# A change to a kernel

A Trainium2 kernel in raw Bass. Each change is traced through the code before it is run; then its result is given, and at the end why.

## The inputs

From the reference program:

~~~python
kernel_name = 'mk_macaron_d1_jaxref_r8_aa1f4d'
~~~

The reference program's inputs, by name, type and shape:

~~~text
L0_attn_x: float32 [4, 512, 256]
L0_attn_W_in: float32 [256, 256]
L0_attn_W_out: float32 [256, 256]
L0_attn_log_A: float32 [32, 8]
L0_attn_W_dt: float32 [32, 256]
L0_attn_b_dt: float32 [32]
L0_ffn_gate_w: float32 [16, 256]
L0_ffn_gate_b: float32 [16]
L0_ffn_w1_shared: float32 [256, 176]
L0_ffn_w2_shared: float32 [176, 256]
L0_ffn_w3_shared: float32 [256, 176]
L0_ffn_w1_routed: float32 [16, 256, 176]
L0_ffn_w2_routed: float32 [16, 176, 256]
L0_ffn_w3_routed: float32 [16, 256, 176]
~~~

## The kernel

This version passes the check below. Parts that the changes do not touch are left out, as marked.

~~~python
import concourse.bass as bass
from concourse import mybir
from contextlib import ExitStack
import numpy as np
B, T, D = 4, 512, 256
H = 176
NE, TOPK = 16, 4
HEADS = 32
P = 128
N = B * T
NT = N // P
DC = D // P
# ... lines 13 to 36 left out
SHARED_BEHIND = (0, 5, 13, 21, 32)
MEASURED = 7
SCALED = ((0, 4), (4, 8), (8, EARLY_TILES))
TABLE_AFTER = 76
SH_BEFORE, SH_ENDS, SH_LAST = 1, 12, NT
HID_AHEAD = 6
SUMS_AFTER = {12: (0, 1), 13: (2, 3), 14: (4, 5, 6, 7)}
CHAIN_HIGHS = {1: (6, 7, 8, 9), 5: (10,), 8: (11,)}
PICK_HIGHS = {0: 12, 2: 13, 4: 14, 6: 15}
LATE_AFTER = (6, 8, 10, 12)
ROUTED = ((0, NT - 3), (NT - 3, NT))
LAST_SILU = NT - 4
X_GROUPS = ((0, 4), (4, 8), (8, NT))
EPS = 1e-5
ROUND = float(2 ** 23 * P)
W13 = DC * 2 * H
W2C = 2 * D
WE = W13 + W2C
GS = 2 * H + NE
WSH = DC * GS + W2C
# ... lines 57 to 63 stand in the diff
MW = 3 * DC * D
UP_AGAIN = [sum(e >= MAMBA_E for e in u) for u in (DVE_UP, POOL_UP)]
SET_SIGMOID, SET_SQRT, SET_LN_EXP, SET_SILU = 2, 3, 6, 18
C_ID, C_TOK, C_IE, C_SEG, C_ONE, C_GB, C_MB = 0, 128, 144, 160, 176, 177, 193
NCST = C_MB + 4
H_TRI, H_ONE, H_I4 = 0, 128, 256
H_EV = H_I4 + TOPK * P
NHCST = H_EV + 2
def build(nc, x_d, w13r_d, w2r_d, w13s_d, w2s_d, wm_d, cst_d, hcst_d, out_d):
    f32, f32r, f16, i32, u32 = (mybir.dt.float32, mybir.dt.float32r, mybir.dt.float16,
                                mybir.dt.int32, mybir.dt.uint32)
    ALU = mybir.AluOpType
    ACT = mybir.ActivationFunctionType
    AX = mybir.AxisListType
    ds = bass.ds
    ctx = ExitStack()
    with ctx:
        def sb(name, shape, dt=f32):
            return ctx.enter_context(nc.sbuf_tensor(name, shape, dt))
        def sem(name):
# ... lines 84 to 89 left out
        w_routed = sb("w_routed", [P, NE, 2, WE], f32r)
        w_shared = sb("w_shared", [P, 2, WSH], f32r)
# ... lines 92 to 95 left out
        stage = [sb("stage0", [P, WSH]), sb("stage1", [P, WE])]
        xres = sb("xres", [P, NT, D])
        r_base = -(-nc.sbuf_base // 32) * 32
        ring_r = sb("ring_r", [P, 2048], f32r)
        raw_ring = nc.alloc_sbuf_tensor_at("raw_ring", [P, 2048], f32, offset=r_base)
        ring_f = sb("ring_f", [P, 2048])
        ring_x = sb("ring_x", [P, 1024], f32r)
        xT = [[ring[:, (b * 2 + h) * 256:(b * 2 + h + 1) * 256] for h in range(2)] for ring in (ring_r, ring_x) for b in range(2)]
        hT = [[ring_r[:, 1024 + (b * 2 + h) * 256:1024 + (b * 2 + h + 1) * 256] for h in range(2)] for b in range(2)]
        ring_g = sb("ring_g", [P, (XG - UN) * D])
        xg = [ring_f[:, k * D:(k + 1) * D] for k in range(UN)] + [ring_g[:, k * D:(k + 1) * D] for k in range(XG - UN)]
        hid = [ring_f[:, 1024 + b * 2 * P:1024 + (b + 1) * 2 * P] for b in range(2)]
        up = [stage[1][:, 512 + b * H:512 + (b + 1) * H] for b in range(2)]
        yb = [ring_f[:, 1536 + b * D:1536 + (b + 1) * D] for b in range(2)]
        ring_h = ring_f[:, :].bitcast(f16)
        oh = ring_h[:, 2048:3072].rearrange("p (t k e) -> p t k e", t=NT, k=TOPK)
        prod = ring_f[:, 0:1024].rearrange("p (t k e) -> p t k e", t=NT, k=TOPK)
# ... lines 113 to 116 left out
                          [picks[b].rearrange("p (s k) -> p s k", k=TOPK) for b in (0, 2, 4)])
        pickB, pickS = ([picks[b].rearrange("p (k s) -> p k s", k=TOPK) for b in (h, h + 2, 4 + h)] for h in range(2))
        cst = sb("cst", [P, NCST])
        hcst = sb("hcst", [P, NHCST], f16)
        ident = cst[:, C_ID:C_ID + P]
        w2_shared = raw_shared[0:HC, 1, DC * GS:WSH]
        i4 = hcst[:, H_I4:H_EV].rearrange("p (s k) -> p s k", k=TOPK)
        hTe = [raw_ring[0:HC, b * 256:(b + 1) * 256] for b in range(3)]
        sh_out = [raw_ring[:, 768 + b * D:768 + (b + 1) * D] for b in range(4)]
        hTs = [raw_ring[0:HC, b * 512:(b + 1) * 512] for b in range(4)]
        lg = sb("lg", [P, NT, NE])
        lg_room = lg[:, :, :].rearrange("p t e -> p (t e)")
        stats = lg_room[:, 0:NT * 6].rearrange("p (t s) -> p t s", s=6)
        mv = lg_room[:, NT * 6:NT * 8].rearrange("p (t s) -> p t s", s=2)
        veps = lg_room[:, NT * 8:NT * 9]
        ntmp = lg_room[:, NT * 9:NT * 10]
        rstd = sb("rstd", [P, NT])
        nmr = sb("nmr", [P, NT])
        rt = [stage[0], stage[1]]
        si = sb("si", [P, NT * TOPK], i32)
# ... lines 137 to 142 stand in the diff
        r1 = lambda a, b: rt[1][:, a:b]
        te = r0(1104, 1104 + NT_TE)[0:1, :].bitcast(i32)
        lohi = r0(1040, 1104).bitcast(f16)
        v8 = r0(0, 128).rearrange("p (t k) -> p t k", k=8)
        i8 = r0(128, 256).bitcast(u32).rearrange("p (t k) -> p t k", k=8)
        wsum = r0(320, 336)
        rawlg = r1(0, 256)
        by_expert = lambda a: a.rearrange("p (e t) -> p e t", e=NE)
        in_order = lambda a: a.rearrange("p (e t) -> p t e", e=NE)
        by_block = lambda a: a.rearrange("p (t e) -> p t e", e=NE)
        segments, rank = r1(0, 256), r1(0, 256)
        step_up, taken = ring_f[:, 0:256], ring_f[:, 0:256]
        whole_pad = ring_f[:, 0:NE * (NT + 1)].rearrange("p (e t) -> p e t", e=NE)
        counted, nth, waiting = ring_f[:, 272:528], ring_f[:, 272:528], ring_f[:, 0:256]
        current = ring_f[:, 528:528 + NE * NT + 1]
        teq = r1(1128, 1128 + NT_TE).bitcast(f16).rearrange("p (h s) -> p h s", h=2)
        m_w = [stage[0][:, 0:512], stage[0][:, 512:1024], stage[1][:, 0:512]]
        m_xT = [mroom[:, b * 512:(b + 1) * 512] for b in range(2)]
        m_xp = mroom[:, 1024:1536]
        m_xn = [mroom[:, 1536 + b * 512:2048 + b * 512].rearrange("p (t d) -> p t d", t=MT) for b in range(2)]
        m_y = [mroom[:, 2560 + b * 512:3072 + b * 512] for b in range(2)]
        early_rows = [r1(0, D), r1(D, 2 * D), r1(864, 864 + D), lg_room[:, 0:D],
                      raw_shared[:, 0, DC * GS:DC * GS + D], raw_shared[:, 0, DC * GS + D:WSH]]
        cg = [mroom[:, 3584 + b * TOPK * D:3584 + (b + 1) * TOPK * D].rearrange("p (k d) -> p k d", k=TOPK) for b in range(LATE)]
        shared_rows = [r0(b * D, (b + 1) * D) for b in range(4)]
        early_stats = r1(1120, 1192).rearrange("p (t s) -> p t s", s=6)
        early_mv = r1(1192, 1216).rearrange("p (t s) -> p t s", s=2)
        early_veps, early_tmp = hid_room[:, 512:512 + EARLY_TILES], hid_room[:, 528:528 + EARLY_TILES]
        cgl = [mroom[:, b * TOPK * D:(b + 1) * TOPK * D].rearrange("p (k d) -> p k d", k=TOPK) for b in range(LATE)]
        hidb = [r0(b * H, (b + 1) * H) for b in range(HID_AHEAD)]
        hidb += [mroom[:, 8 * TOPK * D + b * H:8 * TOPK * D + (b + 1) * H] for b in range(8)]
        xT4 = [[ring_r[:, (b * 2 + h) * 256:(b * 2 + h + 1) * 256] for h in range(2)] for b in range(4)]
        late = [w_routed[:, g, 0, :].bitcast(f32) for g in range(MAMBA_E, NE)]
        xn = [[late[(t // 4 + 2 * f) % 4][:, t % 4 * D:(t % 4 + 1) * D] for t in range(NT)] for f in range(2)]
        hidk = ([r1(256, 256 + H)] + [r1(512 + b * H, 512 + (b + 1) * H) for b in range(3)]
                + [r0(336 + b * H, 336 + (b + 1) * H) for b in range(4)]
                + [raw_shared[:, 0, DC * GS + b * H:DC * GS + (b + 1) * H] for b in range(2)]
# ... lines 180 to 186 stand in the diff
        q_xT, q_xp, q_z, q_y = [pb[3], pb[0]], [pb[4], pb[5], pb[2]], [pb[6], pb[1]], pb[7]
        p_xT, p_h, p_hT, p_y = pb[0:2], pb[2:4], pb[4:6], pb[6:8]
        p_xA, p_hA = pb[0:2] + pb[6:8], pb[2:6]
        p_slot = pb[1][:, 0:256]
        p_if4, p_rw = pb[1][:, 0:64], pb[1][:, 64:80]
        p_first, p_base = pb[1][:, 0:256], pb[1][:, 0:256]
        p_up, p_mine, p_diag = pb[1][:, 256:512], pb[1][:, 256:512], pb[1][:, 256:512]
        p_past, p_begun = pb[0][:, 0:NT * NE], pb[0][:, NT * NE:2 * NT * NE]
        p_new, p_place, p_place_tile = p_begun, pb[0][:, 256:258], pb[0][:, 258:260]
        p_sig = [pb[0][:, 0:ROUTED[0][1] * NE], pb[1][:, 128:128 + (NT - ROUTED[1][0]) * NE]]
        p_slotf, p_si, p_loi, p_hii = (pb[0][:, k * 64:(k + 1) * 64] for k in range(4))
        p_si, p_loi, p_hii = p_si.bitcast(i32), p_loi.bitcast(i32), p_hii.bitcast(i32)
        p_lohi = pb[0][:, 128:256].bitcast(i32)
        p_pre, p_tot, p_tok, p_te = (pb[0][:, 0:NT * NE], pb[0][:, NT * NE:2 * NT * NE], pb[1][:, 0:NS],
                                     pb[1][0:1, 128:128 + NT_TE])
        s_cst = sem("constants_loaded")
        s_hcst = sem("half_constants_loaded")
        s_x = [sem(f"x_loaded{i}") for i in range(4)]
        s_wsh = sem("shared_up_loaded")
# ... lines 206 to 246 left out
        s_yw = [sem(f"y_written{b}") for b in range(2)]
        s_sig = sem("sigmoid_ready")
        s_mem = sem("members_ready")
        s_cum = sem("counts_ready")
        s_pk = sem("picks_ready")
        s_pkb = sem("pick_tiles_ready")
        s_pka = sem("pick_slots_ready")
        s_pkd = sem("picks_used")
        s_te = sem("tile_ends_ready")
        s_ted = sem("tile_experts_summed")
        s_rt = sem("tile_experts_ready")
        s_ti = sem("token_indices_ready")
        s_cg = [sem(f"late_rows_gathered{b}") for b in range(LATE_WHOLE)]
        s_ct = [[sem(f"last_rows_gathered{b}_{q}") for q in range(TOPK)] for b in range(LATE - LATE_WHOLE)]
        s_sf = sem("shared_added_first")
        s_cd = sem("combined")
        s_er = [sem(f"early_row_fetched{r}") for r in range(ROWS)]
        s_ea = sem("early_added")
        s_wo = sem("mamba_out_loaded")
        s_dv = sem("dve_chain")
# ... lines 267 to 273 stand in the diff
            return e - NHD + 1 if f == 0 else NE - NHD + e - MAMBA_E + 1
        def combined_before(f, t):
            return TOPK * (f * LATE + max(0, t - EARLY_TILES))
        def combined_to(f, t):
            pair = t // 2
            if tile_by_tile(f, pair):
                return combined_before(f, t + 1)
            return combined_before(f, 2 * pair) + 2 * (TOPK - 1) + t % 2 + 1
        def gathered(f, t, q):
            i = t - EARLY_TILES
            return (s_cg[i], 16 * TOPK * (f + 1)) if i < LATE_WHOLE else (s_ct[i - LATE_WHOLE][q], 16 * (f + 1))
        def scaled(c):
            early = EARLY_TILES // MT
            return c // 2 + 1 if c < early else c - early + 1 + len(SCALED)
        def tiles_before(t):
            return min(NS, 4 * (t + 1) + NE - 1)
        def written(f, b, n):
            return 16 * (f * tiles_of(b, 2) + (n - b + 1) // 2)
        def early_after(n):
            return max(4 * (n // TOPK) + EARLY_FIRST, EARLY_FIRST + 7 * n // 5)
# ... lines 294 to 308 left out
        def part(c, q, u=None):
            w = P * len(tiles(c))
            return slice(q * w, (q + 1) * w) if u is None else slice(q * w + u * P, q * w + (u + 1) * P)
        def whole(c):
            return slice(0, DC * P * len(tiles(c)))
        def at_end(stage, g):
            return lambda c: stage(g) if c == NMC - 1 else None
        def staggered(stages):
            for s in range(NMC + M_LAG):
                for lag, stage_of in stages:
                    if 0 <= s - lag < NMC:
                        stage_of(s - lag)
# ... lines 321 to 339 left out
        def _(sp):
            x_v = x_d.rearrange("(t p) d -> p t d", p=P)
            for q in range(4):
                sp.dma_start(xres[:, 4 * q:4 * q + 4, :], x_v[:, 4 * q:4 * q + 4, :]).then_inc(s_x[q], 16)
                if q == 0:
                    sp.dma_start(cst[:, :], cst_d).then_inc(s_cst, 16)
                    sp.dma_start(raw_shared[:, 1, 0:DC * GS], w13s_d).then_inc(s_wsh, 16)
            sp.dma_start(w2_shared, w2s_d).then_inc(s_wsd, 16)
            sp.dma_start(hcst[:, :], hcst_d).then_inc(s_hcst, 16)
            def load_experts(g):
                e = slice(2 * g, 2 * g + 2)
                sp.dma_start(raw_routed[g][:, :, 1, 0:W13], w13r_d[e].rearrange("e p c -> p e c")).then_inc(s_we[g], 16)
                sp.dma_start(raw_routed[g][:, :, 1, W13:WE], w2r_d[e].rearrange("e p c -> p e c")
                             ).then_inc(s_we[g], 16)
            def load_late(e):
                lo = raw_routed[e // 2][:, e % 2, 1, :]
                sp.dma_start(lo[:, 0:W13], w13r_d[e]).then_inc(s_wf[e - MAMBA_E], 16)
                sp.dma_start(lo[:, W13:WE], w2r_d[e]).then_inc(s_wf[e - MAMBA_E], 16)
            def xn_out(f, t):
                sp.wait_ge(s_xn, f * NT + t + 1)
                sp.dma_start(xn_dram[t * P:(t + 1) * P, :], xn[f][t]).then_inc(s_xw[t // 4], 16)
            def y_out(f, i, c):
                j = i * UN + c
                sp.wait_ge(s_yo, f * NS + j + 1)
                sp.dma_start(ys_dram[ds(j * P, P), :], yb[c % 2]).then_inc(s_yw[c % 2], 16)
            def hid_out(f, t):
                sp.wait_ge(s_m, f * STEPS + t + 1)
                sp.dma_start(hid_dram[t * P:(t + 1) * P, :], hidk[t]).then_inc(s_hw[t // 4], 16)
            def shared_out(t):
                sp.wait_ge(s_eo, t + 1)
                sp.dma_start(sh_dram[t * P:(t + 1) * P, :], sh_out[t % 4]).then_inc(s_sw[t % 4], 16)
            def shared_in(t):
                if t >= 4:
                    sp.wait_ge(s_sf, t - 3)
                sp.dma_start(shared_rows[t % 4], sh_dram[t * P:(t + 1) * P, :]).then_inc(s_cs[t % 4], 16)
            def hid_in(t):
                if t >= len(hidb):
                    sp.wait_ge(s_st, (t - len(hidb)) // 2 + 1)
                sp.dma_start(hidb[t % len(hidb)], hid_dram[t * P:(t + 1) * P, :]).then_inc(s_hl[t // 2], 16)
            for g in range(MAMBA_E // 2):
                load_experts(g)
            for f in range(2):
                if f == 1:
                    sp.wait_ge(m_s["res"], NMC)
# ... lines 384 to 397 left out
                if f == 1:
                    for g in range(NG):
                        sp.wait_ge(s_hw[g], group(0))
                    sp.wait_ge(s_rt, 2)
                    for t in range(HID_AHEAD):
                        hid_in(t)
                else:
                    sp.wait_ge(s_et, NT)
                    sp.wait_ge(s_rt, 1)
                    for b in range(4):
                        sp.wait_ge(s_sw[b], 16 * (NT // 4))
# ... lines 409 to 413 left out
                    sp.wait_ge(s_sf, NT)
                    sp.dma_start(stage[0][:, 0:1024], wm_d[:, 0:1024]).then_inc(s_wm, 16)
                with sp.Fori(1 if f else SHARED_BEHIND[-1] // UN, NS // UN) as i:
# ... lines 417 to 420 left out
                if f == 0:
                    sp.wait_ge(s_ea, EARLY)
                    sp.dma_start(stage[1][:, 0:512], wm_d[:, 1024:MW]).then_inc(s_wo, 16)
# ... lines 424 to 426 left out
            for t in range(NT):
                sp.wait_ge(s_sa, t // 2 + 1)
                if t >= EARLY_TILES:
                    sp.wait_ge(s_cd, combined_to(1, t))
                sp.dma_start(o_v[:, t:t + 1, :], xres[:, t:t + 1, :]).then_inc(s_out, 16)
            sp.wait_ge(s_out, 16 * NT)
        @block.gpsimd
        def _(pool):
# ... lines 435 to 445 left out
            def norm(f, t):
# ... lines 447 to 449 left out
                if f == 1:
# ... lines 451 to 453 left out
                    if t == NT // 2:
                        pool.wait_ge(m_s["res"], NMC)
                pool.tensor_scalar(xn[f][t], xres[:, t, :], rstd[:, t:t + 1], nmr[:, t:t + 1], ALU.mult, ALU.add
# ... lines 457 to 463 left out
            def fetch_early(f, n):
                t, q = divmod(n, TOPK)
                if q == 0:
                    for b in range(2):
                        pool.wait_ge(s_yw[b], written(f, b, tiles_before(t)))
                if n >= ROWS:
                    pool.wait_ge(s_ea, f * EARLY + n - ROWS + 1)
                pool.indirect_dma_start(early_rows[n % ROWS], None, ys_dram[0:tiles_before(t) * P, :],
                                        bass.IndirectOffsetOnAxis(ap=si[:, n:n + 1], axis=0)
                                        ).then_inc(s_er[n % ROWS], 16)
            def combine(f, t):
                for b in range(2):
                    pool.wait_ge(s_yw[b], written(f, b, tiles_before(t)))
                for q in range(TOPK):
                    n = t * TOPK + q
                    room = (cgl if f else cg)[t - EARLY_TILES]
                    pool.indirect_dma_start(room[:, q, :], None, ys_dram[0:tiles_before(t) * P, :],
                                            bass.IndirectOffsetOnAxis(ap=si[:, n:n + 1], axis=0)
                                            ).then_inc(gathered(f, t, q)[0], 16)
            def normalise(c):
                pool.wait_ge(m_s["scale"], scaled(c))
                pool.wait_ge(m_s["xt"], c - 1)
                for q, t in enumerate(tiles(c)):
                    last = pool.tensor_scalar(m_xn[c % 2][:, q, :], xres[:, t, :], rstd[:, t:t + 1], nmr[:, t:t + 1],
                                              ALU.mult, ALU.add)
                last.then_inc(m_s["xn"], 1)
            for f in range(2):
                for t in range(NT):
                    norm(f, t)
                for e in range(0 if f == 0 else MAMBA_E, NE):
                    low_expert(f, e)
                pool.wait_ge(s_ti, f + 1)
                for g in range(NG):
                    pool.wait_ge(s_xw[g], group(f))
                for j in range(NS):
                    gather(f, j)
                    for n in range(EARLY):
                        if early_after(n) == j:
                            fetch_early(f, n)
                for n in range(EARLY):
                    if n >= IN_LOOP:
                        fetch_early(f, n)
                pool.wait_ge(s_y, (f + 1) * NS)
                for t in range(EARLY_TILES, NT):
                    combine(f, t)
                for c in range(NMC - POOL_CHUNKS if f == 0 else NMC, NMC):
                    normalise(c)
        @block.scalar
        def _(act):
# ... lines 513 to 515 left out
            def high_up(f, e):
# ... lines 517 to 523 left out
                act.activation(w_routed[:, e, 0, 0:W13], raw_routed[e // 2][:, e % 2, 1, 0:W13], ACT.Copy)
            def high_down(e):
                act.activation(w_routed[:, e, 0, W13:WE], raw_routed[e // 2][:, e % 2, 1, W13:WE], ACT.Copy
# ... lines 527 to 533 left out
            def act_x(base):
                def stage(i, c):
                    n, b = base + i * UN + c, c % 2
                    act.wait_ge(s_xt, n + 1)
                    act.activation(xT[c % 4][0], p_xT[b][:, 0:DC * P], ACT.Copy).then_inc(s_xhi, 1)
                return stage
            def act_ht(f):
                def stage(i, c):
# ... lines 542 to 545 left out
                    act.activation(hT[b][0], p_hT[b][:, 0:2 * P], ACT.Copy).then_inc(s_hhi, 1)
                return stage
            def act_first(f, base):
                def stage(i, c):
                    n, b = i * UN + c, c % 2
                    act.wait_ge(s_h, base + n + 1)
                    act.activation(up[b], p_h[b][:, H:2 * H], ACT.Copy).then_inc(s_a, 1)
                return stage
            def act_slot_out(f):
                def stage(i, c):
                    b = c % 2
                    act.wait_ge(s_y, f * NS + i * UN + c + 1)
                    if not (isinstance(i, int) and i * UN + c < 2):
                        act.wait_ge(s_yw[b], 16 * (f * tiles_of(b, 2) + i * (UN // 2) + c // 2))
                    act.activation(yb[b], p_y[b][:, 0:D], ACT.Copy).then_inc(s_yo, 1)
                return stage
            def early_root(g):
# ... lines 563 to 566 left out
                act.activation(rstd[:, tt], rstd[:, tt], ACT.Exp, scale=-0.5).then_inc(m_s["r0"], 1)
# ... lines 568 to 578 left out
            def xs_high(f, t):
# ... lines 580 to 582 left out
                act.activation(xT4[t % 4][0], p_xA[t % 4][:, 0:DC * P], ACT.Copy).then_inc(s_xhi, 1)
# ... lines 584 to 586 left out
            def logits(f, t):
                act.wait_ge(s_h, f * STEPS + t + 1)
                act.activation(rawlg[:, t * NE:(t + 1) * NE], p_hA[t % 4][:, 2 * H:GS], ACT.Copy).then_inc(s_lg, 1)
# ... lines 590 to 593 left out
            def copy_early(n):
# ... lines 595 to 597 left out
                act.activation(hTe[n % 3], turned(n)[0:HC, 0:2 * P], ACT.Copy).then_inc(s_eh, 1)
            def evict_early(t):
# ... lines 600 to 602 left out
                act.activation(sh_out[t % 4], p_yE[t % 2][:, 0:D], ACT.Copy, scale=0.5).then_inc(s_eo, 1)
# ... lines 604 to 608 left out
            def copy_hidden(pair):
# ... lines 610 to 612 left out
                act.activation(hTs[pair % 4], p_hS[pair % 2][0:HC, :], ACT.Copy).then_inc(s_hs, 1)
            def scale_pick(f, t):
# ... lines 615 to 618 left out
                act.activation(pickS[t % 3], slots, ACT.Copy, scale=cst[:, C_TOK + t:C_TOK + t + 1]
                               ).then_inc(s_pk, 1)
            table(SET_SQRT)
            for f in range(2):
                base = f * STEPS
                for t in range(NT):
                    if f == 0 and t == 0:
                        deviation(0, slice(0, 4))
                        act.wait_ge(s_wsh, 16)
                        act.activation(w_shared[:, 0, 0:DC * GS], raw_shared[:, 1, 0:DC * GS], ACT.Copy
# ... lines 629 to 633 left out
                    if f == 1 and t == 2:
                        next_root(1)
# ... lines 636 to 665 left out
                    for n in steps_in_picks(t) if f == 0 else ():
                        shared_step(n)
                if f == 0:
                    for n in range(SH_LAST, NT + 1):
                        shared_step(n)
                    evict_early(NT - 1)
                base += NT
                if f == 1:
                    for g in range(NG):
                        act.wait_ge(s_hw[g], group(0))
                else:
                    for b in range(4):
                        act.wait_ge(s_sw[b], 16 * (NT // 4))
                pipeline(act, NS, [(LAG_H + 1, act_first(f, base)), (LAG_T + 1, act_ht(f)), (LAG_X, act_x(base)),
                                   (LAG_H + 1, act_silu(base)), (LAG_Y + 1, act_slot_out(f)), (LAG_Y + 1, act_roots(f))],
                         looped=EARLY_FIRST)
                for pair in range(NT // 2 if f else 0):
                    copy_hidden(pair)
                if f == 0:
# ... lines 685 to 691 stand in the diff
                        if c < EARLY_TILES // MT:
                            return
                        tt = slice(*CHUNKS[c])
                        act.wait_ge(m_s["var"], scaled(c))
                        act.activation(rstd[:, tt], veps[:, tt], ACT.Ln).then_inc(m_s["ln"], 1)
                        act.wait_ge(m_s["ln"], scaled(c))
                        act.activation(rstd[:, tt], rstd[:, tt], ACT.Exp, scale=-0.5).then_inc(m_s["r0"], 1)
                    def next_root(g):
                        tt = slice(*NEXT[g])
                        act.wait_ge(m_s["var2"], g + 1)
                        act.activation(rstd[:, tt], veps[:, tt], ACT.Ln).then_inc(m_s["ln2"], 1)
                        act.wait_ge(m_s["ln2"], g + 1)
                        act.activation(rstd[:, tt], rstd[:, tt], ACT.Exp, scale=-0.5).then_inc(m_s["r02"], 1)
                    def normalise(c):
                        if c >= NMC - POOL_CHUNKS:
                            return
                        act.wait_ge(m_s["scale"], scaled(c))
                        if c >= 2:
                            act.wait_ge(m_s["xt"], c - 1)
                        for q, t in enumerate(tiles(c)):
                            last = act.activation(m_xn[c % 2][:, q, :], xres[:, t, :], ACT.Identity,
                                                  bias=nmr[:, t:t + 1], scale=rstd[:, t:t + 1])
                        last.then_inc(m_s["xn"], 1)
                    def x_in(c):
                        act.wait_ge(m_s["xt"], c + 1)
                        if c >= 2:
                            act.wait_ge(m_s["xp"], c - 1)
                        act.activation(m_xT[c % 2][:, whole(c)], q_xT[c % 2][:, whole(c)], ACT.Copy).then_inc(m_s["xin"], 1)
                    def xp_in(c):
                        act.wait_ge(m_s["xp"], c + 1)
                        if c >= 1:
                            act.wait_ge(m_s["z"], c)
                        act.activation(m_xp[:, whole(c)], q_xp[c % 3][:, whole(c)], ACT.Copy).then_inc(m_s["xps"], 1)
# ... lines 725 to 739 stand in the diff
                        act.activation(m_t[b][:, whole(c)], m_t[b][:, whole(c)], ACT.Exp, scale=-1.0).then_inc(m_s["exp"], 1)
# ... lines 741 to 753 stand in the diff
            def link(ins):
                chain[0] += 1
                ins.then_inc(s_dv, 1)
                dve.wait_ge(s_dv, chain[0])
            def mark(ins):
                chain[0] += 1
                ins.then_inc(s_dv, 1)
                return chain[0]
            def statistics(t):
                return dve.bn_stats(stats[:, t, :], xres[:, t, :])
            def variances(first, end):
                for t in range(first, end):
                    last = dve.bn_aggr(mv[:, t, :], stats[:, t, :])
                link(last)
                dve.tensor_scalar(rstd[:, first:end], mv[:, first:end, 1], EPS, None, ALU.add).then_inc(s_ln, 1)
            def scales(n, first, end):
                tt = slice(first, end)
                dve.wait_ge(s_sd, n + 1)
                link(dve.reciprocal(rstd[:, tt], rstd[:, tt]))
                dve.scalar_tensor_tensor(nmr[:, tt], mv[:, tt, 0], -1.0, rstd[:, tt], ALU.mult, ALU.mult
                                         ).then_inc(s_nm, 1)
            def dve_x(base):
                def stage(i, c):
                    b = c % 4
                    dve.wait_ge(s_xhi, base + i * UN + c + 1)
                    dve.tensor_tensor(xT[b][1], p_xT[c % 2][:, 0:DC * P], xT[b][0].bitcast(f32),
# ... lines 780 to 796 left out
            def xs_low(f, t):
                dve.wait_ge(s_xhi, f * STEPS + t + 1)
                dve.tensor_tensor(xT4[t % 4][1], p_xA[t % 4][:, 0:DC * P], xT4[t % 4][0].bitcast(f32), ALU.subtract
# ... lines 800 to 816 left out
            def route_members(f):
# ... lines 818 to 820 left out
                for n, (first, end) in enumerate(ROUTED):
                    dve.wait_ge(s_sig, 2 * f + n + 1)
                    link(dve.tensor_tensor(lg[:, first:end, :], p_sig[n].rearrange("p (t e) -> p t e", e=NE),
                                           cst[:, C_GB:C_GB + NE].unsqueeze(1).broadcast_to((P, end - first, NE)), ALU.add))
# ... lines 825 to 831 left out
                ie = cst[:, C_IE:C_IE + NE]
# ... lines 833 to 837 left out
            def route_weights(f):
                v4 = v8[:, :, 0:TOPK]
                link(dve.tensor_reduce(wsum, v4, AX.X, ALU.add))
# ... lines 841 to 843 left out
            def route_slots(f):
                ones = cst[:, C_ONE:C_ONE + 1].broadcast_to((P, NT * NE))
# ... lines 846 to 851 left out
                link(dve.tensor_tensor_scan(counted, segments, p_tot, 0.0, ALU.mult, ALU.add))
                dve.tensor_tensor(p_first, counted, p_tot, ALU.subtract)
                link(dve.tensor_scalar(p_up, counted, P / 2 - 0.5, ROUND, ALU.add, ALU.add))
# ... lines 855 to 858 left out
                link(dve.tensor_tensor_scan(nth, ones, p_begun, 0.0, ALU.mult, ALU.add))
                dve.tensor_scalar(by_expert(waiting), p_begun.rearrange("p (t e) -> p e t", e=NE), 0.0, None, ALU.is_equal)
                link(dve.tensor_tensor(by_block(p_past), by_block(p_pre), in_order(rank), ALU.add))
# ... lines 862 to 864 left out
                link(dve.tensor_tensor_scan(current[:, 1:NE * NT + 1], waiting, p_mine, 0.0, ALU.mult, ALU.add))
# ... lines 866 to 868 left out
                dve.tensor_tensor(by_block(p_base), by_block(p_past), last_tile, ALU.add)
                link(dve.tensor_tensor(by_block(step_up), by_block(p_new), last_tile, ALU.subtract))
                dve.tensor_reduce(p_place, p_diag.rearrange("p (h s) -> p h s", h=2), AX.X, ALU.add)
                link(dve.scalar_tensor_tensor(taken, p_past, 0.0, step_up, ALU.is_ge, ALU.mult))
                dve.tensor_scalar(p_place_tile, p_place, 1.0 / P, -1.0, ALU.mult, ALU.add)
                sl = p_slot.rearrange("p (t e) -> p t e", e=NE)
                link(dve.tensor_tensor(p_slot, p_base, taken, ALU.add))
# ... lines 876 to 878 left out
                link(dve.tensor_reduce(p_slotf, prod.rearrange("p t k e -> p (t k) e"), AX.X, ALU.add))
# ... lines 880 to 917 left out
            def row_added(f, n):
# ... lines 919 to 924 left out
                dve.scalar_tensor_tensor(xres[:, t, :], early_rows[r], wk[:, n:n + 1], xres[:, t, :],
                                         ALU.mult, ALU.add).then_inc(s_ea, 1)
# ... lines 927 to 929 left out
            def spread(g):
# ... lines 931 to 934 left out
                dve.tensor_scalar(early_veps[:, tt], early_mv[:, tt, 1], EPS, None, ALU.add).then_inc(m_s["var"], 1)
            def shared_rows_first(f):
                def stage(i, c):
# ... lines 938 to 942 left out
                    dve.tensor_tensor(xres[:, t, :], xres[:, t, :], shared_rows[b], ALU.add).then_inc(s_sf, 1)
# ... lines 944 to 953 left out
            def add(f, t, q, wait):
# ... lines 955 to 959 left out
                dve.scalar_tensor_tensor(xres[:, t, :], rows[:, q, :], wk[:, n:n + 1], xres[:, t, :],
                                         ALU.mult, ALU.add).then_inc(s_cd, 1)
            def combine_first(pair, halves):
                if tile_by_tile(0, pair):
                    for b in halves:
                        t = 2 * pair + b
                        for q in range(TOPK):
                            add(0, t, q, combined_before(0, t) + q if q else None)
                    return
                done = combined_before(0, 2 * pair)
                for q in range(TOPK):
                    for b in range(2):
                        add(0, 2 * pair + b, q, done + 2 * q + b - 1 if q else None)
            def shared_sum(pair):
# ... lines 974 to 977 left out
                dve.scalar_tensor_tensor(xp, p_yS[pair % 4][:, :], 0.5, xp, ALU.mult, ALU.add).then_inc(s_sa, 1)
            def combine_last(t):
                if t == NT - 1:
                    dve.wait_ge(s_sa, NT // 2)
                for q in range(TOPK):
                    add(1, t, q, combined_before(1, t) + q if q else None)
# ... lines 984 to 986 left out
            def newton_on(n, r, v, w, mean, shift, ready, count, done):
# ... lines 988 to 994 left out
                elif n == 2:
                    newton[0] = mark(dve.tensor_scalar(w, w, -0.5, 1.5, ALU.mult, ALU.add))
                elif n == 3:
                    newton[0] = mark(dve.tensor_tensor(r, r, w, ALU.mult))
                else:
                    dve.scalar_tensor_tensor(shift, mean, -1.0, r, ALU.mult, ALU.mult).then_inc(done, 1)
            def newton_step(n, tt, ready, count, done):
                newton_on(n, rstd[:, tt], veps[:, tt], ntmp[:, tt], mv[:, tt, 0], nmr[:, tt], ready, count, done)
            def early_newton(n, g):
                tt = slice(*SCALED[g])
                newton_on(n, rstd[:, tt], early_veps[:, tt], early_tmp[:, tt], early_mv[:, tt, 0], nmr[:, tt],
                          m_s["r0"], g + 1, m_s["scale"])
# ... lines 1007 to 1011 left out
            def shared_up():
                dve.wait_ge(s_shi, 1)
                up = slice(0, DC * GS)
                dve.tensor_tensor(w_shared[:, 1, up], raw_shared[:, 1, up], w_shared[:, 0, up].bitcast(f32),
                                  ALU.subtract).then_inc(s_slo, 1)
            for f in range(2):
# ... lines 1018 to 1069 left out
                else:
# ... lines 1071 to 1075 left out
                    def combined(c):
                        if c < EARLY_TILES // MT:
                            return
                        combine_first(tiles(c)[0] // 2, [t % 2 for t in tiles(c)])
                        dve.wait_ge(s_cd, combined_to(0, tiles(c)[-1]))
                        for t in tiles(c):
                            last = statistics(t)
                        link(last)
                        for t in tiles(c):
                            last = dve.bn_aggr(mv[:, t, :], stats[:, t, :])
                        link(last)
                        tt = slice(*CHUNKS[c])
                        dve.tensor_scalar(veps[:, tt], mv[:, tt, 1], EPS, None, ALU.add).then_inc(m_s["var"], 1)
                    def own_step(n):
                        def stage_of(c):
                            if c in (1, 3):
                                early_newton(n, c // 2 + 1)
                            if c >= EARLY_TILES // MT:
                                newton_step(n, slice(*CHUNKS[c]), m_s["r0"], scaled(c), m_s["scale"])
                        return stage_of
                    def next_step(n):
                        return lambda g: newton_step(n, slice(*NEXT[g]), m_s["r02"], g + 1, m_s["scale2"])
# ... lines 1098 to 1105 stand in the diff
                            dve.wait_ge(m_s["y"], c - 1)
                        if tiles(c)[0] * P % T:
                            dve.wait_ge(m_s["scan"], c)
                        for q in range(DC):
                            qs = part(c, q)
                            end = part(c - 1, q).stop if c else 1
                            first = m_y[(c - 1) % 2][:, end - 1:end]
                            last = dve.tensor_tensor_scan(m_y[c % 2][:, qs], m_t[c % 2][:, qs], q_xp[c % 3][:, qs],
                                                          first if tiles(c)[0] * P % T else 0.0, ALU.mult, ALU.add)
                        last.then_inc(m_s["scan"], 1)
                    def residual(c):
                        dve.wait_ge(m_s["y"], c + 1)
                        n = len(tiles(c))
                        xr = xres[:, slice(*CHUNKS[c]), :]
                        dve.tensor_tensor(xr, xr, q_y[:, 0:n * D].rearrange("p (t d) -> p t d", t=n), ALU.add
                                          ).then_inc(m_s["res"], 1)
                    def next_statistics(c):
                        dve.wait_ge(m_s["res"], c + 1)
                        for t in tiles(c):
                            last = statistics(t)
                        if c >= NMC - 3:
                            link(last)
                    def next_variances(g):
# ... lines 1129 to 1132 left out
                        dve.tensor_scalar(veps[:, tt], mv[:, tt, 1], EPS, None, ALU.add).then_inc(m_s["var2"], 1)
# ... lines 1134 to 1136 left out
                    staggered([(3, softplus), (1, own[0]), (4, residual), (1, own[1]), (1, own[2]), (1, own[3]),
                               (1, own[4]), (3, scan), (0, combined), (4, next_statistics),
                               (2, at_end(next_variances, 0)), (3, at_end(next_scales, 0)),
                               (4, at_end(next_variances, 1))])
        @block.tensor
        def _(pe):
# ... lines 1143 to 1154 left out
            def pe_x(f, base):
                def stage(i, c):
                    b, k = c % 2, c % XG
                    pe.wait_ge(s_g[k], 16 * (f * tiles_of(k, XG) + i * (PE_UN // XG) + c // XG + 1))
                    pe.wait_ge(s_xlo, base + i * PE_UN + c - 1)
                    for q in range(DC):
# ... lines 1161 to 1163 left out
            def pe_hidden(base):
                def stage(i, c):
# ... lines 1166 to 1171 left out
                    mm3(p_h[b][:, 0:2 * H], [(hi[:, q * P:(q + 1) * P], lo[:, q * P:(q + 1) * P],
                                              w(P, 0, q * 2 * H, 2 * H), w(P, 1, q * 2 * H, 2 * H)) for q in range(DC)]
# ... lines 1174 to 1201 left out
            def turn_x(f, t):
                pe.wait_ge(s_xn, f * NT + t + 1)
                if f == 1 and t == 3:
                    pe.wait_ge(m_s["res"], NMC)
                if t >= 4:
                    pe.wait_ge(s_xlo, f * STEPS + t - 3)
                for q in range(DC):
                    last = pe.transpose(p_xA[t % 4][:, q * P:(q + 1) * P], xn[f][t][:, q * P:(q + 1) * P], ident)
                last.then_inc(s_xt, 1)
            def hidden(f, t):
# ... lines 1212 to 1216 left out
                mm3(p_hA[b][:, 0:GS], [(xT4[b][0][:, q * P:(q + 1) * P], xT4[b][1][:, q * P:(q + 1) * P],
                                        w_shared[:, 0, q * GS:(q + 1) * GS], w_shared[:, 1, q * GS:(q + 1) * GS])
                                       for q in range(DC)]).then_inc(s_h, 1)
# ... lines 1220 to 1285 left out
            for f in range(2):
# ... lines 1287 to 1321 left out
                if f == 0:
                    pe.wait_ge(s_wm, 16)
                    def turn(c):
                        pe.wait_ge(m_s["xn"], c + 1)
                        if c >= 2:
                            pe.wait_ge(m_s["xin"], c - 1)
                        for q in range(DC):
                            for u in range(len(tiles(c))):
                                last = pe.transpose(q_xT[c % 2][:, part(c, q, u)],
                                                    m_xn[c % 2][:, u, q * P:(q + 1) * P], ident)
                        last.then_inc(m_s["xt"], 1)
                    def by_channel(c, out, m, src):
                        for e in range(DC):
                            for q in range(DC):
                                last = pe.matmul(out[:, part(c, e)],
                                                 m_w[m][:, q * D + e * P:q * D + (e + 1) * P],
                                                 src[:, part(c, q)], start=(q == 0), stop=(q == DC - 1))
                        return last
                    def inputs(c):
                        pe.wait_ge(m_s["xin"], c + 1)
                        if c >= 3:
                            pe.wait_ge(m_s["scan"], c - 2)
                        by_channel(c, q_xp[c % 3], 0, m_xT[c % 2]).then_inc(m_s["xp"], 1)
# ... lines 1345 to 1351 stand in the diff
                        if c == 0:
                            pe.wait_ge(s_wo, 16)
                        if c >= 1:
                            pe.wait_ge(m_s["res"], c)
                        for u in range(len(tiles(c))):
                            for q in range(DC):
                                last = pe.matmul(q_y[:, u * D:(u + 1) * D],
# ... lines 1359 to 1365 stand in the diff
    c[:, C_TOK:C_TOK + NT] = np.arange(NT)[None, :] * P + np.arange(P)[:, None]
    c[:, C_IE:C_IE + NE] = np.arange(NE)
    c[:, C_SEG + 1:C_SEG + NT] = 1.0
    c[:, C_ONE] = 1.0
    h = np.zeros((P, NHCST), np.float16)
    h[:, H_TRI:H_TRI + P] = np.triu(np.ones((P, P)), 1)
    h[:, H_ONE:H_ONE + P] = 1.0
    h[:, H_I4:H_EV] = np.repeat(np.arange(P), TOPK)
    h[:, H_EV:] = np.arange(2 * P).reshape(2, P).T // NT
    return c, h
def kernel(**inputs):
    import concourse.bacc as bacc
    from concourse.bass_utils import run_bass_kernel_spmd
    a = {k: np.asarray(v) for k, v in inputs.items()}
    w13 = np.concatenate([a["L0_ffn_w1_routed"], a["L0_ffn_w3_routed"]], axis=2)
    w13r = np.ascontiguousarray(w13.reshape(NE, DC, P, 2 * H).transpose(0, 2, 1, 3)).reshape(NE, P, W13)
    w2r = np.zeros((NE, P, 2, D), np.float32)
    w2r[:, :, 0] = a["L0_ffn_w2_routed"][:, 0:P]
    w2r[:, 0:HB, 1] = w2r[:, 64:64 + HB, 1] = a["L0_ffn_w2_routed"][:, P:H]
    w2r = w2r.reshape(NE, P, W2C)
    w13s = np.concatenate([a["L0_ffn_w1_shared"], a["L0_ffn_w3_shared"], a["L0_ffn_gate_w"].T], axis=1)
    w13s = np.ascontiguousarray(w13s.reshape(DC, P, GS).transpose(1, 0, 2)).reshape(P, DC * GS)
# ... lines 1388 to 1390 left out
    wm = np.concatenate([w.reshape(DC, P, D).transpose(1, 0, 2).reshape(P, DC * D) for w in wm], axis=1)
    cst, hcst = _constants()
    cst[:, C_GB:C_GB + NE] = a["L0_ffn_gate_b"][None, :]
    cst[:, C_MB:C_MB + DC] = a["L0_attn_log_A"].reshape(DC, P).T
    cst[:, C_MB + DC:C_MB + 2 * DC] = np.repeat(a["L0_attn_b_dt"], hd).reshape(DC, P).T
    arrays = {
        "x_in": a["L0_attn_x"].reshape(N, D), "w13r": w13r, "w2r": w2r, "w13s": w13s, "w2s": w2s,
        "wm": wm, "cst": cst, "hcst": hcst,
# ... lines 1399 to 1407 left out
~~~

## The check

Each version is built for the chip and then run in the instruction-level simulator with its race detector on. The run must end, and the outputs must be finite and agree with the reference within bounds. A version can fail by a data race, a semaphore race, a deadlock, NaN or inf, wrong values, a read of memory that it has not written, or a refusal by the build. The simulator fills memory that was never written with NaN and refuses most reads of bytes that still belong to an earlier tile.

## Change 1, to the kernel above

~~~diff
--- before.py
+++ after.py
@@ -57,7 +57,7 @@
 MT = 2
 CHUNKS = [(t, t + MT) for t in range(0, NT - MT, MT)] + [(t, t + 1) for t in range(NT - MT, NT)]
 NMC = len(CHUNKS)
-POOL_CHUNKS = 3
+POOL_CHUNKS = 6
 NEXT = [(0, NT - MT), (NT - MT, NT)]
 M_LAG = 4
 MAMBA_E = 12
@@ -137,6 +137,8 @@
         wk = sb("wk", [P, NT * TOPK])
         tokidx = sb("tokidx", [P, NS], i32)
         nega = sb("nega", [P, DC])
+        negb = sb("negb", [P, DC])
+        shift = sb("shift", [P, DC])
         hid_room = sb("hid_room", [P, 4 * H])
         hid += [hid_room[:, b * 2 * P:(b + 1) * 2 * P] for b in range(2)]
         r0 = lambda a, b: rt[0][:, a:b]
@@ -180,7 +182,6 @@
                 + [hid_room[:, b * H:(b + 1) * H] for b in range(4)]
                 + [ring_f[:, 1536 + b * H:1536 + (b + 1) * H] for b in range(2)])
         m_t = [ring_f[:, b * 512:(b + 1) * 512] for b in range(2)]
-        m_r = [ring_f[:, 1024 + b * 512:1024 + (b + 1) * 512] for b in range(2)]
         pb = [ctx.enter_context(nc.psum_tensor(f"bank{i}", [P, 512], f32)) for i in range(8)]
         p_hS, p_yS = [pb[0], pb[3]], [pb[1], pb[2], pb[4], pb[5]]
         p_hE, p_yE = [pb[4], pb[5], pb[7], pb[2]], [pb[6], pb[3]]
@@ -267,7 +268,7 @@
         s_fin = sem("layer_done")
         s_out = sem("out_written")
         m_s = {n: sem("m_" + n) for n in ("var2", "ln2", "r02", "scale2", "var", "ln", "r0", "scale", "xn", "xt", "xin", "xp", "xps", "z",
-                                          "abs", "relu", "exp", "log", "sp", "a", "scan", "y", "res", "neg")}
+                                          "abs", "exp", "log", "sp", "a", "scan", "y", "res", "neg")}
         def tiles_of(k, ring):
             return -(-(NS - k) // ring)
         def highs(f, e):
@@ -685,7 +686,11 @@
                     act.activation(nega[:, :], cst[:, C_MB:C_MB + DC], ACT.Exp).then_inc(m_s["neg"], 1)
                     act.wait_ge(m_s["neg"], 1)
                     act.activation(nega[:, :], nega[:, :], ACT.Copy, scale=-1.0).then_inc(m_s["neg"], 1)
+                    act.activation(negb[:, :], cst[:, C_MB + DC:C_MB + 2 * DC], ACT.Copy, scale=-1.0).then_inc(m_s["neg"], 1)
                     act.wait_ge(m_s["neg"], 2)
+                    for q in range(DC):
+                        act.activation(shift[:, q:q + 1], cst[:, C_MB + DC + q:C_MB + DC + q + 1], ACT.Copy,
+                                       scale=nega[:, q:q + 1]).then_inc(m_s["neg"], 1)
                     def root(c):
                         if c in (1, 3):
                             early_root(c // 2 + 1)
@@ -725,15 +730,11 @@
                     def logarithm(c):
                         b = c % 2
                         act.wait_ge(m_s["z"], c + 1)
-                        if c == 1:
-                            for k in range(2):
-                                act.wait_ge(s_yw[k], 16 * tiles_of(k, 2))
                         if c >= 2:
                             act.wait_ge(m_s["scan"], c - 1)
                         for q in range(DC):
                             qs = part(c, q)
                             bias = cst[:, C_MB + DC + q:C_MB + DC + q + 1]
-                            act.activation(m_r[b][:, qs], q_z[b][:, qs], ACT.Relu, bias=bias)
                             last = act.activation(m_t[b][:, qs], q_z[b][:, qs], ACT.Abs, bias=bias)
                         last.then_inc(m_s["abs"], 1)
                         act.wait_ge(m_s["abs"], c + 1)
@@ -741,13 +742,15 @@
                         act.wait_ge(m_s["exp"], c + 1)
                         act.activation(m_t[b][:, whole(c)], m_t[b][:, whole(c)], ACT.Ln, bias=1.0).then_inc(m_s["log"], 1)
                     def decay(c):
+                        if c == 0:
+                            act.wait_ge(m_s["neg"], 3 + DC)
                         act.wait_ge(m_s["sp"], c + 1)
                         for q in range(DC):
                             qs = part(c, q)
                             last = act.activation(m_t[c % 2][:, qs], m_t[c % 2][:, qs], ACT.Exp,
-                                                  scale=nega[:, q:q + 1])
+                                                  bias=shift[:, q:q + 1], scale=nega[:, q:q + 1])
                         last.then_inc(m_s["a"], 1)
-                    staggered([(3, at_end(next_root, 0)), (2, xp_in), (3, decay), (1, normalise), (1, x_in), (2, logarithm), (0, root)])
+                    staggered([(3, at_end(next_root, 0)), (3, decay), (2, xp_in), (1, normalise), (1, x_in), (2, logarithm), (0, root)])
         @block.vector
         def _(dve):
             chain = [0]
@@ -1098,8 +1101,14 @@
                     own = [own_step(n) for n in range(5)]
                     following = [next_step(n) for n in range(5)]
                     def softplus(c):
+                        if c == 0:
+                            dve.wait_ge(m_s["neg"], 3)
                         dve.wait_ge(m_s["log"], c + 1)
-                        dve.tensor_tensor(m_t[c % 2][:, whole(c)], m_t[c % 2][:, whole(c)], m_r[c % 2][:, whole(c)], ALU.add).then_inc(m_s["sp"], 1)
+                        for q in range(DC):
+                            qs = part(c, q)
+                            last = dve.scalar_tensor_tensor(m_t[c % 2][:, qs], q_z[c % 2][:, qs], negb[:, q:q + 1],
+                                                            m_t[c % 2][:, qs], ALU.max, ALU.add)
+                        last.then_inc(m_s["sp"], 1)
                     def scan(c):
                         dve.wait_ge(m_s["a"], c + 1)
                         if c >= 2:
@@ -1345,7 +1354,7 @@
                     def step_sizes(c):
                         pe.wait_ge(m_s["xps"], c + 1)
                         if c >= 2:
-                            pe.wait_ge(m_s["abs"], c - 1)
+                            pe.wait_ge(m_s["sp"], c - 1)
                         by_channel(c, q_z[c % 2], 1, m_xp).then_inc(m_s["z"], 1)
                     def outputs(c):
                         pe.wait_ge(m_s["scan"], c + 1)
@@ -1359,7 +1368,7 @@
                                                  m_y[c % 2][:, part(c, q, u)],
                                                  m_w[2][:, q * D:(q + 1) * D], start=(q == 0), stop=(q == DC - 1))
                         last.then_inc(m_s["y"], 1)
-                    staggered([(2, inputs), (2, step_sizes), (1, turn), (3, outputs)])
+                    staggered([(2, inputs), (1, turn), (2, step_sizes), (3, outputs)])
 def _constants():
     c = np.zeros((P, NCST), np.float32)
     c[:, C_ID:C_ID + P] = np.eye(P)
~~~

### Trace

1. The hunks, in order.
   - `POOL_CHUNKS` 3→6: splits `normalise` between ACT and Pool; touches `m_xn`, `m_s["xn"]`, `m_s["xt"]`, `m_s["scale"]`.
   - New `negb`, `shift`, each `[P, DC]` f32.
   - `m_r` (`ring_f[:, 1024:2048]`) removed.
   - Semaphore `relu` removed.
   - ACT set-up of `negb` and `shift`, with more `neg` increments.
   - `logarithm`: Relu and the `s_yw` wait removed.
   - `decay`: bias `shift`, a wait on `neg`; ACT stage order moves `decay` before `xp_in`.
   - `softplus`: reads `q_z` (banks 6 and 1) and `negb`.
   - `step_sizes`: waits on `sp` in place of `abs`.
   - PE stage order: `turn` before `step_sizes`.

2. Chunk numbers. `CHUNKS` has 7 pairs from `range(0, 14, 2)` and 2 singles, so `NMC` = 9. Before, ACT normalised chunks 0–5 and Pool 6–8. After, ACT does 0–2 and Pool 3–8. `SCALED` holds `(8, EARLY_TILES)`, so `EARLY_TILES` exceeds 8 and `early` is at least 4. Thus `scaled(2)` = 2 and `scaled(3)` = 3//2+1 = 2.

3. Does the algebra still hold? Before, softplus was relu(z+b) + log(1+exp(-|z+b|)). Now `ALU.max` with -b, then add, gives max(z,-b) + log term, which is softplus minus b. `decay` computes exp(nega·that + `shift`) with `shift` = b·nega, so b is restored. The values agree.

4. Are the new operands legal and written? `softplus` has one PSUM tensor (`q_z`), one SBUF tensor (`m_t`) and a `[P,1]` scalar `negb`; the Trainium skill's PSUM page allows VectorE one PSUM tensor input. `negb` is the third `neg` increment and DVE waits for 3. The `shift` columns are increments 4 and 5, and `decay(0)` waits for `3 + DC` = 5. The `neg` wait for 2 has all increments on ACT, whose queue the skill calls strict FIFO, and `nega`'s copy stands before `negb`'s. This closes.

5. Is the removed `s_yw` wait still needed? It stood beside the first use of odd-parity `m_r`, whose range 1536:2048 is that of `yb`. `m_t` spans `ring_f[:, 0:1024]` only, and no `m_r` access remains in the printed code. It goes with its buffer.

6. Is `q_z` kept until DVE has read it? `step_sizes(2)` overwrites `q_z[0]` after `sp >= 1`, which the last `q` of `softplus(0)` raises. ACT's Abs read precedes it through `abs`, `exp` and `log`. The `m_t` reuse in `logarithm(c)` waits for `scan >= c-1`. Both close.

7. Can the reordering deadlock? At ACT s=3, `decay(0)` waits for `sp >= 1`; DVE `softplus(0)` at s=3 needs `log >= 1`, raised by ACT's `logarithm(0)` at s=2. That needs `z >= 1`, from PE `step_sizes(0)` at s=2, now after `turn(1)`. `turn(1)` needs `normalise(1)`, issued on ACT at s=2 after `xp_in(0)`, which needs only `inputs(0)`, PE's first stage at s=2. No cycle. At s=4, `step_sizes(2)` needs `sp >= 1`, already raised at s=3. For middle chunks the same offsets hold. Pool reaches `normalise(3)` after `combine`, whose printed waits are on `s_yw` only. No cycle appears.

8. Now the shared counter `m_s["xn"]`. PE `turn(c)` does `pe.wait_ge(m_s["xn"], c + 1)`, so `turn(2)` needs 3. The intended increments are ACT 0, 1, 2, then Pool 3 onward. Can Pool's chunk 3 increment come before ACT's chunk 2?
   Pool: `pool.wait_ge(m_s["scale"], scaled(c))` is `scale >= 2`; `pool.wait_ge(m_s["xt"], c - 1)` is `xt >= 2`, meaning `turn(0)` and `turn(1)` are done. Neither says that ACT has finished `normalise(2)`.
   ACT: `normalise(2)` needs `scale >= 2` and `xt >= 1`, and stands at s=3.

9. Is there an indirect order, through `scale`? `scale` = 2 comes from `early_newton` of group 1, at DVE s=2, fed by `early_root` of group 1 at ACT s=1. That ACT instruction precedes `normalise(2)`, so it orders nothing after it.
   Was the old boundary ordered? With early 4 or 5, Pool chunk 6 needs the scale of chunk 6, fed by `root(6)` at ACT s=6, which stands last in that s, after `normalise(5)`. ACT's queue order therefore put the increment of chunk 5 first. The new boundary falls on an early chunk pair (2, 3) sharing one scale group, so that link is gone.

10. Follow the values. After `turn(1)`, `xn` = 2 and `xt` = 2. ACT's queue is then `x_in(1)`, `logarithm(0)`, `root(2)`, `decay(0)`, `xp_in(1)`, `normalise(2)`. If Pool has finished issuing its gathers, it may run chunk 3 at once into `m_xn[1]` (free after `turn(1)`) and raise `xn` to 3.
    PE at s=3 runs `inputs(1)`, which needs `xin >= 2`, then `turn(2)`, which needs `xn >= 3` and `xin >= 1`. Pool's increment satisfies it, though `m_xn[0]` still holds chunk 0. ACT's `normalise(2)` stands behind `xp_in(1)`, which waits for `inputs(1)`; nothing holds `turn(2)` back until then.
    The wait for 3 can therefore be met by either of two unordered increments, from ACT or from Pool. A consequence is that `turn(2)` reads `m_xn[0]` beside ACT's write of it.

11. Later chunks 3–8 are all on Pool, each after the previous in program order, with `xt >= c-1` guarding the buffer. No second engine boundary exists, so the fault is at chunks 2 and 3 only.

12. Weighing. The algebra, `shift`/`negb` and stage orders close. The `xn` counter is raised by ACT (chunk 2) and Pool (chunk 3) with no order between them, on any schedule. The root fault is the ambiguous wait in `turn(2)`; the data race on `m_xn[0]` follows from it and ranks second. The forecast is a semaphore race on `m_xn`'s counter `xn`.

Verdict before the run: it fails with a semaphore race (chance of passing: 7 in 100).

### Result

The version failed with a semaphore race.

~~~text
SemaphoreRace: PE (I-8613) waits for semaphore $226 m_xn >= 3, which can be met by Pool (I-1164) (incremented it to 3) and also by Activation (I-2910) (incremented it to 4): on hardware the wait may pass after either.
~~~

## Trying a fix

Step 8 found this: PE's `turn(2)` waits for `m_xn` >= 3, Pool's `normalise(3)` is the increment to 3, and Activation's `normalise(2)` the one to 4. The repair can order ACT's last increment before Pool's first; a Pool wait on `xn` does so at the only handover.

~~~diff
--- before.py
+++ after.py
@@ -485,4 +485,6 @@
                 pool.wait_ge(m_s["scale"], scaled(c))
                 pool.wait_ge(m_s["xt"], c - 1)
+                if c == NMC - POOL_CHUNKS:
+                    pool.wait_ge(m_s["xn"], c)
                 for q, t in enumerate(tiles(c)):
                     last = pool.tensor_scalar(m_xn[c % 2][:, q, :], xres[:, t, :], rstd[:, t:t + 1], nmr[:, t:t + 1],
~~~

Only ACT can bring `xn` to 3, so Pool's increments now come after those that `turn(0)` to `turn(2)` count. ACT's path to `normalise(2)` needs chunk 0's decay and `xp_in(1)`, neither of which needs Pool's chunk 3, and Pool's gathers are issued before the new wait. No cycle is seen. What remains is a second fault hidden until now, in the PSUM reads of `softplus` or in unprinted lines. Chance of passing: 87 in 100.

The patched version passed the check.

The run confirms that one Pool wait at chunk `NMC - POOL_CHUNKS` removes the ambiguous count and brings no deadlock; the patched version was not run on a chip. The patch cures the fault. All of change 1 stays, `POOL_CHUNKS = 6` included. It gives up one overlap: Pool's chunk 3 can no longer run beside ACT's chunk 2. The change's other hunks passed together and were not tested singly.

## Why change 1 failed

The deciding rule comes from the message: increments with no order between them must not both be able to meet one wait. Before the change, chunk 6 probably could not be ready before ACT's own `root(6)`, issued after `normalise(5)`; this rests on the unprinted `EARLY_TILES`. A chip would be exposed too: `turn(2)` could read `m_xn[0]` before or while ACT writes chunk 2. The Trainium skill's overview page says engines synchronise only through semaphores.

The trace in hindsight. The forecast was right, and steps 8 and 10 decided it.

Step 9 relied on `EARLY_TILES`, whose value is left out; "With early 4 or 5" is a guess. The result settles the doubt about the new boundary, not the one about the old. It leaves the data race on `m_xn[0]` unreported; the patched version removes it, since `turn(2)` can no longer pass before ACT's chunk 2 is written.

To carry over. When a constant moves the point where one engine hands a shared semaphore count to another, check that the second engine's first increment is still ordered after the first engine's last, or after the waits that the first engine's increments are meant to meet, since the old boundary may have had such an order through another dependency.
